# A change to a kernel

A Trainium2 kernel in raw Bass. Each change is traced through the code before it is run; then its result is given, and at the end why.

## The inputs

The reference program's inputs, by name, type and shape:

~~~text
x: float32 [2, 256, 512]
ctx_4096: float32 [2, 512, 512]
L0_attn_Wq: float32 [512, 512]
L0_attn_Wk: float32 [512, 128]
L0_attn_Wv: float32 [512, 128]
L0_attn_Wo: float32 [512, 512]
L0_xattn_Wq: float32 [512, 512]
L0_xattn_bq: float32 [512]
L0_xattn_Wk: float32 [512, 512]
L0_xattn_bk: float32 [512]
L0_ffn_w_gate: float32 [1376, 512]
L0_ffn_w_up: float32 [1376, 512]
L0_ffn_w_down: float32 [512, 1376]
~~~

## The kernel

This version passes the check below. Parts that the changes do not touch are left out, as marked.

~~~python
from contextlib import ExitStack
import numpy as np
import concourse.bass as bass
from concourse import mybir
F32 = mybir.dt.float32
F32R = mybir.dt.float32r
F16 = mybir.dt.float16
BF16 = mybir.dt.bfloat16
ALU = mybir.AluOpType
ACT = mybir.ActivationFunctionType
AX = mybir.AxisListType
P = 128
B, T, D = 2, 256, 512
TT = B * T // P
KD = D // P
HEADS, KV, DH = 32, 8, 16
GROUP = HEADS // KV
NG = B * KV
CTX = 512
PT = CTX // P
INNER = 1376
IT = 11
LAST = INNER - (IT - 1) * P
QK = (HEADS + KV) * DH
QKV = QK + KV * DH
SLOT = 4 * DH
MASKED = -1.0e30
EPS = 1e-5
ROUND = 1.5 * 2.0 ** 23
INTER_SCALE = 1.0 / 16
def inner_rows(it):
    return P if it < IT - 1 else LAST
def decoder_layer(nc, x_d, ctx_d, ctxT_d, wqkv_d, wo_d, xwq_d, xwk_d, bq_d, bk_d,
                  gate_d, up_d, down_d, ident_d, mask_d, rope_d, out_d):
    stack = ExitStack()
    with stack:
        def sb(name, shape, dt=F32, where=stack):
            return where.enter_context(nc.sbuf_tensor(name, shape, dt))
        def sem(name):
            return stack.enter_context(nc.semaphore(name))
# ... lines 41 to 43 left out
        wqkv = sb("wqkv", [P, KD, QKV])
        wo = sb("wo", [P, KD, D])
        xwq = sb("xwq", [P, KD, D])
        xwk = sb("xwk", [P, KD, D])
        amat = sb("amat", [P, KD, D])
        raw = sb("raw", [P, IT * D])
# ... lines 50 to 53 left out
        maskb = sb("maskb", [P, P], BF16)
        maskf = sb("maskf", [P, P])
        rope = sb("rope", [P, 2, 2, DH])
        roped = sb("roped", [P, 2, QK])
        rope_tmp = sb("rope_tmp", [P, QK])
        ubc = sb("ubc", [P, D])
        bqk = sb("bqk", [P, 2, KD])
        bkbc = sb("bkbc", [P, KD, P])
        bqbc = sb("bqbc", [P, KD, P])
        dotp = sb("dotp", [P, 1])
        cvec = sb("cvec", [P, KD + 1])
        vaug = sb("vaug", [P, TT, KV, 2 * DH])
        stat = sb("stat", [P, 2, 6])
        mv = sb("mv", [P, 2, 2])
        veps = sb("veps", [P, 2])
        rstd = sb("rstd", [P, 2])
        neghalf = sb("neghalf", [P, 1])
        ones = sb("ones", [P, P])
        neground = sb("neground", [P, 1])
        mx = sb("mx", [P, 2, 2, GROUP])
        mT = sb("mT", [2 * GROUP, 2, P], F32R)
        oT = sb("oT", [P, 2, T])
        rden = sb("rden", [P, 2, 2, GROUP])
        part = sb("part", [P, 3, 5])
        tot = sb("tot", [P, 3])
        scl = sb("scl", [P, 3])
        inv = sb("inv", [P, 3])
        out_scale = sb("out_scale", [P, 2])
        xr = sb("xr", [P, TT])
        xmx = sb("xmx", [P, TT])
        xnb = sb("xnb", [P, TT])
        xsum = sb("xsum", [P, TT])
        xrs = sb("xrs", [P, TT])
        ctx_tok0 = sb("ctx_tok0", [P, 2, D])
        ctx_tok = [ctx_tok0[:, :, :], xwq[:, 0:2, :]]
        ctx_cols = xwk
        down_q = wqkv[:, :, :].rearrange("p a b -> p (a b)").bitcast(BF16)[:, 0:IT * D]
        early = ExitStack()
        stk = sb("stk", [P, 2, HEADS + KV, 4, DH], F32, early)
        qsT = [sb(f"qsT{b}", [P, HEADS // 2, T], F32R, early) for b in range(B)]
        ksT = sb("ksT", [P, KV // 2, B * T], F32R, early)
        prob = sb("prob", [P, 2, 6 * T], F32, early)
        early.close()
        late = ExitStack()
        ctxT, ctx_n = [None] * B, [None] * B
        ctxT[0] = sb("ctxT0", [P, KD, CTX], F32, late)
        ctx_n[0] = sb("ctx_n0", [P, PT, D], F32, late)
        sb("unused", [P, 2 * (HEADS + KV) * 4 * DH - 2 * KD * CTX], F32, late)
        gT = sb("gT", [P, KD, B * T], F32, late)
        xprob = sb("xprob", [P, 2, CTX], F32, late)
        xprobT = sb("xprobT", [P, 2, PT, P], F32, late)
        ctxT[1] = sb("ctxT1", [P, KD, CTX], F32, late)
        ctx_n[1] = sb("ctx_n1", [P, PT, D], F32, late)
        h_hi = sb("h_hi", [P, KD, B * T], F16, late)
        h_lo = sb("h_lo", [P, KD, B * T], F16, late)
        gate_s = sb("gate_s", [P, 2, T], F32, late)
        inter = sb("inter", [P, 2, T], F32, late)
        in_hi = sb("in_hi", [P, 3, T], F16, late)
        in_lo = sb("in_lo", [P, 3, T], F16, late)
        late.close()
        sb("shared_places", [P, 72 * 256])
        ps = stack.enter_context(nc.psum_tensor("ps", [P, 8, D], F32))
        x_in = [sem(f"x_in{t}") for t in range(TT)]
        ident_in = sem("ident_in")
        wqkv_in = [sem(f"wqkv_in{k}") for k in range(KD)]
        const_in, xw_in, wo_in, raw_in = (
            sem("const_in"), sem("xw_in"), sem("wo_in"), sem("raw_in"))
        ctxT_in, ctx_in = [sem(f"ctxT_in{b}") for b in range(B)], [sem(f"ctx_in{b}") for b in range(B)]
        m_placed = [sem("m_placed0"), sem("m_placed1")]
        out_stored = sem("out_stored")
        consts_set, bkbc_set, stack_set = sem("consts_set"), sem("bkbc_set"), sem("stack_set")
        dot_ready, neground_set = sem("dot_ready"), sem("neground_set")
        var_ready, rstd_ready, xn_ready = sem("var_ready"), sem("rstd_ready"), sem("xn_ready")
        xnT_ps, xnT_sb = sem("xnT_ps"), sem("xnT_sb")
        qkv_ps, rope_read, roped_ready, v_sb = (
            sem("qkv_ps"), sem("rope_read"), sem("roped_ready"), sem("v_sb"))
        hi_ready, lo_ready = sem("hi_ready"), sem("lo_ready")
        stT_ps, stT_act, stT_dve = sem("stT_ps"), sem("stT_act"), sem("stT_dve")
        side_full = [sem(f"side_full{s}") for s in range(4)]
        side_read = [sem(f"side_read{s}") for s in range(4)]
        column_ps, column_read = sem("column_ps"), sem("column_read")
# ... lines 135 to 146 left out
        def bank(n, width=D):
            return ps[:, n, 0:width]
        TILE_BANK = (0, 5, 6, 7)
        def qkv_bank(t):
            return ps[:, 1 + 2 * (t % 2):3 + 2 * (t % 2), :].rearrange("p a b -> p (a b)")
        NST = 5
        def st_bank(s):
            return 5 + s % 3
        def st_evacuated(eng, s):
            if s >= 2 * NST:
                wait_side_read(eng, "st", s)
                return
            if s % 2 == 0:
                eng.wait_ge(stT_act, s // 2 + 1)
            else:
                eng.wait_ge(stT_dve, s // 2 + 1)
        def st_target(s):
            t, n = divmod(s, NST)
            if n < KV // 2:
                return qsT[t // 2][:, 4 * n:4 * n + 4, (t % 2) * P:(t % 2 + 1) * P]
            return ksT[:, 0:4, t * P:(t + 1) * P]
        def group(i):
            b, g = divmod(i, KV)
            return b, g, g // 2, 64 * (g % 2)
        def chunks(w):
            if w < 2:
                return [(P, k * INNER, INNER) for k in range(KD)]
            quarter = (IT - 1) * D // 4
            return [(P, k * quarter, quarter) for k in range(4)] + [(LAST, (IT - 1) * D, D)]
        def tern_target(w):
            return [gate_q[:, :, :].rearrange("p a b -> p (a b)"),
                    up_q[:, :, :].rearrange("p a b -> p (a b)"), down_q][w]
        CH = [0, 4, 8, 13]
        POOL_CHUNKS = [(0, 0), (0, 1), (1, 1)]
        DVE_CHUNKS = [(w, c) for w in range(3) for c in range(len(chunks(w))) if (w, c) not in POOL_CHUNKS]
        def wait_whole(eng, w, c):
            if (w, c) in POOL_CHUNKS:
                eng.wait_ge(pool_whole, POOL_CHUNKS.index((w, c)) + 1)
            else:
                eng.wait_ge(dve_whole, DVE_CHUNKS.index((w, c)) + 1)
        def norm_no(layer, t):
            return t if layer == 0 else TT + 4 * (t // 2) + 2 * (layer - 1) + t % 2
        BESIDE = [
            ([], [], [("pq", 3), ("part", 0)]),
            ([("rot", 3, 0), ("hi", 3, 0)], [("st", 10)], [("pk", 3)]),
            ([("rot", 3, 1), ("hi", 3, 1)], [("st", 11), ("lo", 3, 0)], [("u",), ("whole", 0, 0)]),
            ([("lo", 3, 1), ("st", 12)], [("st", 13)],
             [("a", 0, 0), ("whole", 0, 1), ("tern", 0, 0), ("whole", 0, 2)]),
            ([("st", 14)], [("st", 15)], [("a", 0, 1), ("tern", 0, 1), ("whole", 0, 3)]),
            ([("st", 16), ("tern", 0, 2)], [("st", 17)], [("a", 1, 0), ("tern", 0, 3)]),
            ([("st", 18)], [("st", 19)], [("a", 1, 1)]),
            ([("abs", 1, 0)], [], [("a", 2, 0), ("abs", 1, 1)]),
            ([("abs", 1, 2)], [], [("a", 2, 1), ("abs", 1, 3)]),
            ([("c",)], [], [("a", 3, 0), ("part", 1)]),
            ([], [], [("a", 3, 1), ("whole", 1, 0), ("whole", 1, 1)]),
            ([("tern", 1, 0)], [], [("cc", 0), ("whole", 1, 2), ("whole", 1, 3), ("tern", 1, 1)]),
            ([("cc", 1), ("tern", 1, 2)], [], [("wo", 0), ("tern", 1, 3)]),
            ([("wo", 1)], [], [("n2", 0)]),
            ([("xT", 1, 0), ("n2", 1)], [], [("xT", 1, 1), ("abs", 2, 0)]),
            ([("g", 0, 0), ("abs", 2, 1)], [], [("g", 0, 1), ("abs", 2, 2), ("abs", 2, 3), ("abs", 2, 4)]),
            ([("xs", 0), ("part", 2)], [], [("xs", 1)]),
            ([("xpT", 0), ("whole", 2, 0)], [],
             [("xpT", 1), ("xo", 0), ("whole", 2, 1), ("tern", 2, 0), ("whole", 2, 2)]),
            ([("xo", 1), ("n3", 0), ("tern", 2, 1)], [], [("xT", 2, 0), ("n3", 1), ("whole", 2, 3), ("tern", 2, 2)]),
            ([("whole", 2, 4), ("xT", 2, 1)], [], [("cc", 2), ("tern", 2, 3), ("tern", 2, 4)]),
        ]
        AFTER = [("cc", 3), ("wo", 2),
                 ("ffn", 0), ("wo", 3), ("n2", 2), ("ffn", 1), ("xT", 1, 2), ("n2", 3), ("ffn", 2), ("xT", 1, 3),
                 ("g", 1, 0), ("g", 1, 1), ("ffn", 3), ("xs", 2), ("xs", 3), ("ffn", 4), ("xpT", 2), ("ffn", 5),
                 ("xo", 2), ("xpT", 3), ("ffn", 6), ("n3", 2), ("xo", 3), ("ffn", 7), ("n3", 3), ("xT", 2, 2),
                 ("ffn", 8), ("xT", 2, 3)] + [("ffn", n) for n in range(9, 2 * IT + 1)]
        COLUMN_AT = {2: ("sum", 0), 10: ("sum", 1), 11: ("dot",), 17: ("sum", 2)}
        EARLY = 3
        ST_ON_ACT = (10, 11, 13, 15, 17, 19)
        UP_LOADS, CTX_LOAD, DOWN_LOADS = {4: (0,), 5: (1, 2, 3)}, 8, {10: (0, 1), 11: (2, 3)}
        COLUMNS = sorted(COLUMN_AT)
        def column():
            return ps[:, 2, T:T + 1]
        def column_no(piece):
            return [COLUMN_AT[n] for n in COLUMNS].index(piece) + 1
        def beside(it, slot):
            return BESIDE[it][slot]
        in_bank = ("pq", "pk", "u", "st", "a", "c", "cc", "wo", "xT", "g", "xs", "xpT", "xo")
        SIDE_BANKS = (6, 7, 0, 1)
        side_at, used = {}, [0] * len(SIDE_BANKS)
        def take_banks(pieces, turns):
            for n, piece in enumerate([p for p in pieces if p[0] in in_bank]):
                s = turns[n % len(turns)]
                side_at[piece] = (s, used[s])
                used[s] += 1
        take_banks([p for it in range(NG) for slot in range(3) for p in beside(it, slot)] + beside(NG, 0), (0,))
        take_banks(beside(NG, 1) + beside(NG, 2) + [p for it in range(NG + 1, NG + 4) for slot in range(3)
                                                    for p in beside(it, slot)], (2, 3, 0))
        take_banks(AFTER, (1, 0))
        proj_place = up_q[:, :, :].rearrange("p a b -> p (a b)").bitcast(F32)[:, 0:QK]
        def side_bank(*piece):
            return ps[:, SIDE_BANKS[side_at[piece][0]], :]
        def wait_side(eng, *piece):
            s, n = side_at[piece]
            eng.wait_ge(side_full[s], n + 1)
        def wait_side_read(eng, *piece):
            s, n = side_at[piece]
            eng.wait_ge(side_read[s], n + 1)
        def side_done(*piece):
            return side_read[side_at[piece][0]]
        def whole(eng, unit, w, c):
            if ((w, c) in POOL_CHUNKS) != (unit is nc.gpsimd):
                return
            eng.wait_ge(inv_ready, w + 1)
            rows, at, n = chunks(w)[c]
            v = raw[0:rows, at:at + n]
            unit.tensor_scalar(v, v, inv[0:rows, w:w + 1], ROUND, ALU.mult, ALU.add
                               ).then_inc(pool_whole if unit is nc.gpsimd else dve_whole, 1)
        block = stack.enter_context(nc.Block())
        @block.sync
        def _(sp):
            def load_x(t):
                b, q = divmod(t, 2)
                sp.dma_start(x[:, t, :], x_d[b, q * P:(q + 1) * P, :]).then_inc(x_in[t], 16)
# ... lines 266 to 271 left out
            load_x(3)
            sp.dma_start(xwq[:, :, :], xwq_d.rearrange("(k p) n -> p k n", p=P)).then_inc(xw_in, 16)
            sp.dma_start(xwk[:, :, :], xwk_d.rearrange("(k p) n -> p k n", p=P)).then_inc(xw_in, 16)
            raw_k = raw[:, 0:KD * INNER].rearrange("p (k n) -> p k n", k=KD)
            sp.dma_start(raw_k, gate_d.rearrange("(k p) n -> p k n", p=P)).then_inc(raw_in, 16)
            sp.dma_start(wo[:, :, :], wo_d.rearrange("(k p) n -> p k n", p=P)).then_inc(wo_in, 16)
            def load_context(b):
                sp.dma_start(ctxT[b][:, :, :], ctxT_d[b].rearrange("(k p) n -> p k n", p=P)
                             ).then_inc(ctxT_in[b], 16)
                sp.dma_start(ctx_n[b][:, :, :], ctx_d[b].rearrange("(k p) n -> p k n", p=P)
                             ).then_inc(ctx_in[b], 16)
            def place_maxima(i):
                b, g, gp, base = group(i)
                sp.wait_ge(m_sb, i + 1)
                sp.wait_ge(smax_ps, i + 1)
                for q in range(2):
                    sp.dma_start(qsT[b][base:base + 1, 4 * gp:4 * gp + 4, q * P:(q + 1) * P].bitcast(F32),
                                 mT[GROUP * q:GROUP * q + GROUP, i % 2, :].bitcast(F32)
                                 ).then_inc(m_placed[i % 2], 16)
            for i in range(NG):
                place_maxima(i)
                if i == CTX_LOAD:
                    for n in range(2 * NST, TT * NST):
                        wait_side(sp, "st", n)
                    load_context(0)
                if i in UP_LOADS:
                    for k in UP_LOADS[i]:
                        sp.wait_ge(tern_ready, k + 1)
                        sp.dma_start(raw_k[:, k, :], up_d[k * P:(k + 1) * P, :]).then_inc(raw_in, 16)
                if i in DOWN_LOADS:
                    for k in DOWN_LOADS[i]:
                        sp.wait_ge(tern_ready, CH[1] + k + 1)
                        lo = k * INNER // D
                        hi = min((k + 1) * INNER // D, IT - 1)
                        sp.dma_start(raw[:, lo * D:hi * D].rearrange("p (k n) -> p k n", k=hi - lo),
                                     down_d[lo * P:hi * P, :].rearrange("(k p) n -> p k n", p=P)
                                     ).then_inc(raw_in, 16)
                        if k == KD - 1:
# ... lines 310 to 319 left out
        def _(pool):
# ... lines 321 to 324 left out
            def root(n):
                pool.wait_ge(var_ready, n + 1)
                nc.gpsimd.tensor_tensor(rstd[:, n % 2:n % 2 + 1], veps[:, n % 2:n % 2 + 1],
                                        neghalf[:, :], ALU.pow).then_inc(rstd_ready, 1)
# ... lines 329 to 332 left out
            for s in range(2):
                nc.gpsimd.memset(stk[:, s, HEADS:HEADS + KV, 0, 0:1], -1.0).then_inc(stack_set, 1)
            for n in range(1, TT):
                root(n)
# ... lines 337 to 344 left out
            def side(pieces):
                for piece in pieces:
                    if piece[0] == "whole":
                        whole(pool, nc.gpsimd, *piece[1:])
                    if piece[0] in ("wo", "xo"):
                        root(norm_no(1 if piece[0] == "wo" else 2, piece[1]))
            for it in range(NG + 4):
                i = it - 2
# ... lines 353 to 364 left out
        def _(act):
# ... lines 366 to 369 left out
            def tile_T(t):
                act.wait_ge(xnT_ps, t + 1)
                nc.scalar.copy(xnT[:, :, t * P:(t + 1) * P],
                               bank(TILE_BANK[t]).rearrange("p (k q) -> p k q", k=KD)).then_inc(xnT_sb, 1)
            def heads_high(t, e):
# ... lines 375 to 377 left out
                else:
                    act.wait_ge(stack_set, 4)
                r = roped[:, t % 2, :].rearrange("p (h d) -> p h d", d=DH)
                s = stk[:, t % 2, :, :, :].bitcast(F32R)
                if e == 0:
                    nc.scalar.copy(s[:, 0:HEADS, 1:3, :],
                                   r[:, 0:HEADS, :].unsqueeze(2).broadcast_to([P, HEADS, 2, DH])
                                   ).then_inc(hi_ready, 1)
                else:
                    nc.scalar.copy(s[:, HEADS:, 1:4:2, :],
                                   r[:, HEADS:, :].unsqueeze(2).broadcast_to([P, KV, 2, DH])
                                   ).then_inc(hi_ready, 1)
            def stacks(t):
                for s in range(NST * t, NST * t + NST):
                    if s % 2 == 0:
                        act.wait_ge(stT_ps, s + 1)
                        nc.scalar.copy(st_target(s), bank(st_bank(s)).rearrange("p (a q) -> p a q", a=4)
                                       ).then_inc(stT_act, 1)
            def sum_abs(w, c):
                rows, at, n = chunks(w)[c]
                if c == 0:
                    act.wait_ge(raw_in, 16 * [1, 1 + KD, 2 + 2 * KD][w])
                    if w == 1:
                        act.wait_ge(rope_read, 2 * TT)
                nc.scalar.activation(tern_target(w)[0:rows, at:at + n], raw[0:rows, at:at + n], ACT.Abs,
                                     accum_out=part[0:rows, w, c:c + 1]).then_inc(abs_done, 1)
            def ternary(w, c):
                rows, at, n = chunks(w)[c]
                wait_whole(act, w, c)
                act.wait_ge(abs_done, CH[w + 1])
                act.wait_ge(neground_set, 1)
                nc.scalar.activation(tern_target(w)[0:rows, at:at + n], raw[0:rows, at:at + n], ACT.Sign,
                                     bias=neground[0:rows, :]).then_inc(tern_ready, 1)
            def xattn_prob(t):
                act.wait_ge(xnb_ready, t + 1)
                if t >= 2:
                    wait_side(act, "xpT", t - 2)
                nc.scalar.activation(xprob[:, t % 2, :], side_bank("xs", t), ACT.Exp, bias=xnb[:, t:t + 1],
                                     scale=D ** -0.5, accum_out=xsum[:, t:t + 1]).then_inc(side_done("xs", t), 1)
            def ffn_gate(n):
                it = n % IT
                r = inner_rows(it)
                act.wait_ge(gate_ps, n + 1)
                if n >= 2:
                    act.wait_ge(inter_ready, n - 1)
                nc.scalar.mul(gate_s[0:r, n % 2, :], ps[0:r, 0 + n % 2, 0:T], INTER_SCALE).then_inc(gate_sb, 1)
            def ffn_high(n):
                r = inner_rows(n % IT)
                act.wait_ge(inter_ready, n + 1)
                if n >= 3:
                    act.wait_ge(down_ps, n - 2)
                nc.scalar.copy(in_hi[0:r, n % 3, :], inter[0:r, n % 2, :]).then_inc(in_hi_ready, 1)
            def side(pieces):
                for piece in pieces:
                    kind, arg = piece[0], piece[1:]
                    if kind in ("a", "cc", "g", "xpT"):
                        wait_side(act, *piece)
                    if kind == "a":
                        m, half = arg
                        nc.scalar.copy(amat[:, m, half * T:(half + 1) * T], side_bank(*piece)[:, 0:T]
                                       ).then_inc(side_done(*piece), 1)
                    elif kind == "pq":
                        wait_side(act, *piece)
                        nc.scalar.copy(proj_place[:, 0:D], side_bank(*piece)).then_inc(side_done(*piece), 1)
                    elif kind == "pk":
                        wait_side(act, *piece)
                        nc.scalar.copy(vaug[:, arg[0], :, 0:DH], side_bank(*piece)[:, KV * DH:2 * KV * DH].rearrange(
                            "p (h d) -> p h d", h=KV)).then_inc(v_act, 1)
                        nc.scalar.copy(proj_place[:, D:QK], side_bank(*piece)[:, 0:KV * DH]
                                       ).then_inc(side_done(*piece), 1)
                    elif kind == "u":
                        wait_side(act, *piece)
                        nc.scalar.copy(ubc[:, :], side_bank(*piece)).then_inc(side_done(*piece), 1)
                    elif kind == "hi":
                        heads_high(*arg)
                    elif kind == "st" and arg[0] in ST_ON_ACT:
                        wait_side(act, *piece)
                        nc.scalar.copy(st_target(arg[0]), side_bank(*piece).rearrange("p (a q) -> p a q", a=4)
                                       ).then_inc(side_done(*piece), 1)
                    elif kind == "abs":
                        sum_abs(*arg)
                    elif kind == "tern":
                        ternary(*arg)
                    elif kind == "cc":
                        nc.scalar.copy(ctx_cols[:, :, arg[0] * P:(arg[0] + 1) * P],
                                       side_bank(*piece).rearrange("p (k q) -> p k q", k=KD)
                                       ).then_inc(side_done(*piece), 1)
                    elif kind == "xT":
                        layer, t = arg
                        wait_side(act, *piece)
                        src = side_bank(*piece).rearrange("p (k q) -> p k q", k=KD)
                        if layer == 1:
                            nc.scalar.copy(xnT[:, :, t * P:(t + 1) * P], src).then_inc(side_done(*piece), 1)
                        else:
                            nc.scalar.copy(h_hi[:, :, t * P:(t + 1) * P], src).then_inc(hT_hi, 1)
                    elif kind == "g":
                        b, half = arg
                        for j in range(2):
                            m = 2 * half + j
                            ins = nc.scalar.activation(gT[:, m, b * T:(b + 1) * T],
                                                       side_bank(*piece)[:, j * T:(j + 1) * T],
                                                       ACT.Identity, bias=cvec[:, m:m + 1])
                        ins.then_inc(side_done(*piece), 1)
                    elif kind == "xs":
                        xattn_prob(arg[0])
                    elif kind == "xpT":
                        t = arg[0]
                        if t >= 2:
                            wait_side(act, "xo", t - 2)
                        nc.scalar.copy(xprobT[:, t % 2, :, :], side_bank(*piece).rearrange("p (k q) -> p k q", k=PT)
                                       ).then_inc(side_done(*piece), 1)
                    elif kind == "ffn":
                        if arg[0] < B * IT:
                            ffn_gate(arg[0])
                            ffn_high(arg[0])
            act.wait_ge(consts_set, 3)
            nc.scalar.mul(neground[:, :], neghalf[:, :], 2.0 * ROUND).then_inc(neground_set, 1)
            tile_T(0)
# ... lines 496 to 509 left out
            for it in range(NG + 4):
# ... lines 511 to 519 left out
                if 0 <= i < NG:
                    act.wait_ge(pv_ps, i + 1)
                    if i >= 2:
                        act.wait_ge(oT_ps, i - 1)
                    nc.scalar.copy(oT[:, i % 2, :], bank(7, T)).then_inc(pv_sb, 1)
                side(beside(it, 2))
            side(AFTER)
        @block.vector
        def _(dve):
            steps = [0]
            def link(ins):
                steps[0] += 1
                ins.then_inc(dve_step, 1)
                dve.wait_ge(dve_step, steps[0])
            def tile_of(n):
                return n if n < TT else 2 * ((n - TT) // 4) + n % 2
            def stats(n):
                s = n % 2
                link(nc.vector.bn_stats(stat[:, s, :], x[:, tile_of(n), :]))
                link(nc.vector.bn_aggr(mv[:, s, :], stat[:, s, :]))
                if n >= 2:
                    dve.wait_ge(rstd_ready, n - 1)
                nc.vector.tensor_scalar(veps[:, s:s + 1], mv[:, s, 1:2], EPS, None, ALU.add).then_inc(var_ready, 1)
            def normalise(n, transposed):
                s = n % 2
                dve.wait_ge(rstd_ready, n + 1)
                transposed()
                nc.vector.tensor_scalar(xn[:, s, :], x[:, tile_of(n), :], mv[:, s, 0:1], rstd[:, s:s + 1],
                                        ALU.subtract, ALU.mult).then_inc(xn_ready, 1)
            def rotate(t, e):
                lo, hi = (0, HEADS) if e == 0 else (HEADS, HEADS + KV)
                nh = hi - lo
                if t < EARLY:
                    dve.wait_ge(qkv_ps, 2 * t + e + 1)
                    src = qkv_bank(t)[:, lo * DH:]
                else:
                    name = ("pq" if e == 0 else "pk", t)
                    wait_side_read(dve, *name)
                    src = proj_place[:, lo * DH:hi * DH]
                if t >= 2:
                    dve.wait_ge(hi_ready, 2 * (t - 2) + e + 1)
                to = roped[:, t % 2, lo * DH:hi * DH]
                tmp = rope_tmp[:, lo * DH:hi * DH]
                halves = src[:, 0:nh * DH].rearrange("p (h e d) -> p h e d", e=2, d=DH // 2)
                cos = rope[:, t % 2, 0, :].unsqueeze(1).broadcast_to([P, nh, DH])
                nc.vector.tensor_tensor(to.rearrange("p (h d) -> p h d", d=DH),
                                        src[:, 0:nh * DH].rearrange("p (h d) -> p h d", d=DH), cos, ALU.mult)
                if e == 1 and t < EARLY:
                    nc.vector.tensor_copy(vaug[:, t, :, 0:DH], src[:, nh * DH:nh * DH + KV * DH].rearrange(
                        "p (h d) -> p h d", h=KV)).then_inc(v_sb, 1)
                for half in range(2):
                    sin = rope[:, t % 2, 1, half * 8:half * 8 + 8].unsqueeze(1).broadcast_to([P, nh, DH // 2])
# ... lines 572 to 574 left out
                dve.wait_ge(rope_read, 2 * t + e + 1)
                nc.vector.tensor_tensor(to, to, tmp, ALU.add).then_inc(roped_ready, 1)
            def heads_low(t, e):
                dve.wait_ge(hi_ready, 2 * t + e + 1)
                r = roped[:, t % 2, :].rearrange("p (h d) -> p h d", d=DH)
                s = stk[:, t % 2, :, :, :]
                w = s.bitcast(F32R)
                if e == 0:
                    nc.vector.tensor_tensor(w[:, 0:HEADS, 3, :], r[:, 0:HEADS, :], s[:, 0:HEADS, 1, :],
                                            ALU.subtract).then_inc(lo_ready, 1)
                else:
                    nc.vector.tensor_tensor(w[:, HEADS:, 2, :], r[:, HEADS:, :], s[:, HEADS:, 1, :],
                                            ALU.subtract).then_inc(lo_ready, 1)
            def stacks(t):
                for s in range(NST * t, NST * t + NST):
                    if s % 2 == 1:
                        dve.wait_ge(stT_ps, s + 1)
                        nc.vector.tensor_copy(st_target(s), bank(st_bank(s)).rearrange("p (a q) -> p a q", a=4)
                                              ).then_inc(stT_dve, 1)
# ... lines 594 to 613 left out
            def scale_of(w):
                nc.vector.tensor_scalar(scl[:, w:w + 1], column(), 1.0 / (D * INNER), None,
                                        ALU.mult).then_inc(column_read, 1)
                dve.wait_ge(column_read, column_no(("sum", w)))
                link(nc.vector.tensor_scalar(tot[:, w:w + 1], scl[:, w:w + 1], EPS, None, ALU.add))
                nc.vector.reciprocal(inv[:, w:w + 1], tot[:, w:w + 1]).then_inc(inv_ready, 1)
            def sum_parts(w):
                dve.wait_ge(abs_done, CH[w + 1])
                nc.vector.tensor_reduce(tot[:, w:w + 1], part[:, w, :], AX.X, ALU.add).then_inc(tot_ready, 1)
            def add_self(t):
                wait_side(dve, "wo", t)
                nc.vector.tensor_tensor(x[:, t, :], x[:, t, :], side_bank("wo", t), ALU.add
                                        ).then_inc(side_done("wo", t), 1)
                wait_side_read(dve, "wo", t)
                stats(norm_no(1, t))
            def before(layer, t):
                n = norm_no(layer, t) - 2
                if n >= TT:
                    wait_side(dve, "xT", 1 + (n - TT) % 4 // 2, tile_of(n))
                else:
                    dve.wait_ge(xnT_ps, n + 1)
            def cross_input(t):
                normalise(norm_no(1, t), lambda: before(1, t))
                wait_side_read(dve, "u")
                dve.wait_ge(column_read, column_no(("dot",)))
                dve.wait_ge(xn_ready, norm_no(1, t) + 1)
                link(nc.vector.tensor_tensor_reduce(rope_tmp[:, 0:D], xn[:, norm_no(1, t) % 2, :], ubc[:, :], 1.0,
                                                    0.0, ALU.mult, ALU.add, xr[:, t:t + 1]))
                link(nc.vector.tensor_tensor(xr[:, t:t + 1], xr[:, t:t + 1], cvec[:, KD:KD + 1], ALU.add))
            def x_bias(t):
                c = slice(t, t + 1)
                wait_side(dve, "xs", t)
                link(nc.vector.tensor_reduce(xmx[:, c], side_bank("xs", t), AX.X, ALU.max))
                link(nc.vector.tensor_tensor(xmx[:, c], xmx[:, c], xr[:, c], ALU.add))
                link(nc.vector.tensor_tensor(xnb[:, c], xr[:, c], xmx[:, c], ALU.subtract))
                nc.vector.tensor_scalar(xnb[:, c], xnb[:, c], D ** -0.5, None, ALU.mult).then_inc(xnb_ready, 1)
            def add_cross(t):
                wait_side_read(dve, "xs", t)
                link(nc.vector.reciprocal(xrs[:, t:t + 1], xsum[:, t:t + 1]))
                wait_side(dve, "xo", t)
                nc.vector.scalar_tensor_tensor(out=x[:, t, :], in0=side_bank("xo", t), scalar=xrs[:, t:t + 1],
                                               in1=x[:, t, :], op0=ALU.mult, op1=ALU.add
                                               ).then_inc(side_done("xo", t), 1)
                wait_side_read(dve, "xo", t)
                stats(norm_no(2, t))
            def h_low(t):
                dve.wait_ge(hT_hi, t + 1)
                nc.vector.tensor_tensor(h_lo[:, :, t * P:(t + 1) * P],
                                        side_bank("xT", 2, t).rearrange("p (k q) -> p k q", k=KD),
                                        h_hi[:, :, t * P:(t + 1) * P], ALU.subtract
                                        ).then_inc(side_done("xT", 2, t), 1)
# ... lines 665 to 685 left out
            def take_column(piece):
                dve.wait_ge(column_ps, column_no(piece))
                if piece[0] == "dot":
                    nc.vector.tensor_copy(cvec[:, KD:KD + 1], column()).then_inc(column_read, 1)
                    return
                scale_of(piece[1])
                if piece[1] == 2:
                    link(nc.vector.tensor_tensor(out_scale[:, 0:1], scl[:, 0:1], scl[:, 1:2], ALU.mult))
                    link(nc.vector.tensor_scalar(out_scale[:, 1:2], out_scale[:, 0:1], scl[:, 2:3],
                                                 1.0 / INTER_SCALE, ALU.mult, ALU.mult))
            def side(pieces):
                for piece in pieces:
# ... lines 698 to 718 left out
                    elif kind == "wo":
                        add_self(*arg)
                    elif kind == "n2":
                        cross_input(*arg)
                    elif kind == "xs":
# ... lines 724 to 733 left out
            for it in range(NG + 4):
                i = it - 1
                if 0 <= i < NG:
# ... lines 737 to 739 left out
                    nc.vector.tensor_copy(mT[:, i % 2, :], ps[0:2 * GROUP, 2, 0:P]).then_inc(m_sb, 1)
                if it in COLUMN_AT:
                    take_column(COLUMN_AT[it])
                i = it - 4
                if 0 <= i < NG:
# ... lines 745 to 748 left out
                    for q in range(2):
                        nc.vector.tensor_tensor(
                            ctx_tok[b][:, q, 4 * DH * g:4 * DH * (g + 1)].rearrange("p (h d) -> p h d", d=DH),
                            o[:, q, :, 0:DH],
                            rden[:, i % 2, q, :].unsqueeze(2).broadcast_to([P, GROUP, DH]),
# ... lines 754 to 766 left out
            side(AFTER)
        @block.tensor
        def _(pe):
            def transpose_tile(to, src):
                for k in range(KD):
                    mm = nc.tensor.transpose(to[:, k * P:(k + 1) * P], src[:, k * P:(k + 1) * P], ident[:, :])
                return mm
            def tile_T(t):
                pe.wait_ge(xn_ready, t + 1)
                transpose_tile(bank(TILE_BANK[t]), xn[:, t % 2, :]).then_inc(xnT_ps, 1)
            def project(out, t, e):
                lo, hi = ((0, D), (D, QKV))[e]
                for k in range(KD):
                    if t == 0:
                        pe.wait_ge(wqkv_in[k], 16)
                    mm = nc.tensor.matmul(out, xnT[:, k, t * P:(t + 1) * P], wqkv[:, k, lo:hi],
                                          start=(k == 0), stop=(k == KD - 1))
                return mm
            def stack_T(to, s):
                t = s // NST
                for a in range(4):
                    h = 8 * (s - NST * t) + 2 * a
                    mm = nc.tensor.transpose(to[:, a * P:(a + 1) * P],
                                             stk[:, t % 2, h:h + 2, :, :].rearrange("p h c d -> p (h c d)"),
                                             ident[:, :])
                return mm
            def stacks(t):
                if t == 0:
                    pe.wait_ge(xnT_sb, TT)
                for s in range(NST * t, NST * t + NST):
                    pe.wait_ge(lo_ready, 2 * t + 1 + (s % NST) // (NST - 1))
                    if s >= 3:
                        st_evacuated(pe, s - 3)
                    stack_T(bank(st_bank(s)), s).then_inc(stT_ps, 1)
            def side_products(pieces):
                for piece in pieces:
                    kind, arg = piece[0], piece[1:]
                    if piece in side_at:
                        s, n = side_at[piece]
                        to = side_bank(*piece)
                        if n >= 1:
                            pe.wait_ge(side_read[s], n)
                    if kind in ("u", "a", "c"):
                        pe.wait_ge(xw_in, 32)
                    if kind == "pq":
                        pe.wait_ge(xnT_sb, arg[0] + 1)
                        mm = project(to, arg[0], 0)
                    elif kind == "pk":
                        mm = project(to[:, 0:QKV - D], arg[0], 1)
                    elif kind == "st":
                        n = arg[0]
                        pe.wait_ge(lo_ready, 2 * (n // NST) + 1 + (n % NST) // (NST - 1))
                        mm = stack_T(to, n)
                    elif kind == "a":
                        m, half = arg
                        for k in range(KD):
                            mm = nc.tensor.matmul(to[:, 0:T], xwq[:, k, m * P:(m + 1) * P],
                                                  xwk[:, k, half * T:(half + 1) * T],
                                                  start=(k == 0), stop=(k == KD - 1))
                    elif kind == "u":
                        for k in range(KD):
                            mm = nc.tensor.matmul(to, bkbc[:, k, :], xwq[:, k, :],
                                                  start=(k == 0), stop=(k == KD - 1))
                    elif kind == "c":
                        for k in range(KD):
                            mm = nc.tensor.matmul(to, bqbc[:, k, :], xwk[:, k, :],
                                                  start=(k == 0), stop=(k == KD - 1))
                    elif kind == "cc":
                        t = arg[0]
                        pe.wait_ge(norm_done, 2 * KV * (t // 2 + 1))
                        mm = transpose_tile(to, ctx_tok[t // 2][:, t % 2, :])
                    elif kind == "wo":
                        t = arg[0]
                        wait_side_read(pe, "cc", t)
                        pe.wait_ge(wo_in, 16)
                        for k in range(KD):
                            mm = nc.tensor.matmul(to, ctx_cols[:, k, t * P:(t + 1) * P], wo[:, k, :],
                                                  start=(k == 0), stop=(k == KD - 1))
                    elif kind == "xT":
                        n = norm_no(*arg)
                        pe.wait_ge(xn_ready, n + 1)
                        mm = transpose_tile(to, xn[:, n % 2, :])
                    elif kind == "g":
                        b, half = arg
                        wait_side_read(pe, "xT", 1, 2 * b)
                        wait_side_read(pe, "xT", 1, 2 * b + 1)
                        wait_side_read(pe, "a", KD - 1, 1)
                        wait_side_read(pe, "c")
                        pe.wait_ge(column_read, column_no(("dot",)))
                        for j in range(2):
                            m = 2 * half + j
                            for k in range(KD):
                                mm = nc.tensor.matmul(to[:, j * T:(j + 1) * T], amat[:, k, m * P:(m + 1) * P],
                                                      xnT[:, k, b * T:(b + 1) * T],
                                                      start=(k == 0), stop=(k == KD - 1))
                    elif kind == "xs":
                        t = arg[0]
                        b = t // 2
                        wait_side_read(pe, "g", b, 0)
                        wait_side_read(pe, "g", b, 1)
                        pe.wait_ge(ctxT_in[b], 16)
                        for m in range(KD):
                            mm = nc.tensor.matmul(to, gT[:, m, t * P:(t + 1) * P], ctxT[b][:, m, :],
                                                  start=(m == 0), stop=(m == KD - 1))
                    elif kind == "xpT":
                        t = arg[0]
                        wait_side_read(pe, "xs", t)
                        mm = transpose_tile(to, xprob[:, t % 2, :])
                    elif kind == "xo":
                        t = arg[0]
                        wait_side_read(pe, "xpT", t)
                        pe.wait_ge(ctx_in[t // 2], 16)
                        for k in range(PT):
                            mm = nc.tensor.matmul(to, xprobT[:, t % 2, k, :], ctx_n[t // 2][:, k, :],
                                                  start=(k == 0), stop=(k == PT - 1))
                    elif kind == "ffn":
# ... lines 883 to 887 left out
                    if piece in side_at:
                        mm.then_inc(side_full[s], 1)
            def ffn_up(n):
                b, it = divmod(n, IT)
# ... lines 892 to 904 left out
                for w, where, ready in ((gate_q, 0, gate_ps), (up_q, 2, up_ps)):
                    if n >= 2 and where == 2:
                        pe.wait_ge(inter_ready, n - 1)
                    for k in range(KD):
                        for h in (h_hi, h_lo):
                            mm = nc.tensor.matmul(ps[0:r, where + n % 2, 0:T], w[:, k, cols],
                                                  h[:, k, b * T:(b + 1) * T],
                                                  start=(k == 0 and h is h_hi), stop=(k == KD - 1 and h is h_lo))
                    mm.then_inc(ready, 1)
            def ffn_down(n):
                b, it = divmod(n, IT)
# ... lines 916 to 921 left out
                for q in range(2):
                    for half in (in_hi, in_lo):
                        mm = nc.tensor.matmul(bank(4 + q), half[0:r, n % 3, q * P:(q + 1) * P],
                                              down_q[0:r, it * D:(it + 1) * D],
                                              start=(it == 0 and half is in_hi),
                                              stop=(it == IT - 1 and half is in_lo))
                mm.then_inc(down_ps, 1)
            pe.wait_ge(ident_in, 16)
            tile_T(0)
# ... lines 931 to 938 left out
            pe.wait_ge(v_sb, 1)
            for e, (lo, hi) in enumerate(((0, D), (D, QKV))):
                project(qkv_bank(2)[:, lo:hi], 2, e).then_inc(qkv_ps, 1)
            stacks(1)
            def scores_by_query(i):
                b, g, gp, base = group(i)
                rows = slice(base, base + 64)
                if i == 0:
                    pe.wait_ge(rope_read, 2 * EARLY)
                    pe.wait_ge(v_sb, EARLY)
                if i == KV:
                    pe.wait_ge(v_act, TT - EARLY)
                    for s in range(2 * NST, 4 * NST):
# ... lines 952 to 955 left out
                tri = maskb[:, :].unsqueeze(1)
                nc.tensor.matmul(bank(0).rearrange("p (h k) -> p h k", h=4), identb[:, :],
                                 tri.broadcast_to([P, 4, P]), start=True, stop=False, skip_group_check=True)
                for n in (1, 2):
                    if n == 2 and i >= 1:
                        pe.wait_ge(m_sb, i)
                        if i in COLUMN_AT:
                            pe.wait_ge(column_read, column_no(COLUMN_AT[i]))
                    nc.tensor.matmul(bank(n).rearrange("p (h k) -> p h k", h=2)[:, :, P:2 * P], identb[:, :],
                                     tri.broadcast_to([P, 2, P]), start=True, stop=False, skip_group_check=True)
                for h in range(GROUP):
# ... lines 967 to 969 left out
                for h in range(GROUP):
                    at = P
                    mm = nc.tensor.matmul(ps[:, 1 + h // 2, (h % 2) * T:(h % 2 + 1) * T],
                                          qsT[b][rows, 4 * gp + h, at:at + P], keys,
                                          start=False, stop=True, skip_group_check=True)
                mm.then_inc(smax_ps, 1)
            def maxima_T(i):
                pe.wait_ge(max_done, 2 * (i + 1))
                nc.tensor.transpose(ps[0:2 * GROUP, 2, 0:P], mx[:, i % 2, :, :].rearrange("p q h -> p (q h)"),
                                    ident[:, :]).then_inc(mT_ps, 1)
            def column_sum(piece):
                if piece[0] == "dot":
                    pe.wait_ge(dot_ready, 1)
                    terms = dotp[:, :]
                else:
                    pe.wait_ge(tot_ready, piece[1] + 1)
                    terms = tot[:, piece[1]:piece[1] + 1]
                nc.tensor.matmul(column(), ones[:, :], terms, start=True, stop=True).then_inc(column_ps, 1)
            def scores_by_key(i):
                b, g, gp, base = group(i)
# ... lines 990 to 1000 left out
            def weighted_values(i):
# ... lines 1002 to 1010 left out
                for h in range(GROUP):
                    mm = nc.tensor.matmul(ps[32 * h:32 * h + 32, 7, P:T], vaug[:, 2 * b + 1, g, :],
                                          prob[:, i % 2, 4 * T + h * P:4 * T + (h + 1) * P], start=False,
                                          stop=True, tile_position=(0, 32 * h))
                mm.then_inc(pv_ps, 1)
            def output_T(i):
                pe.wait_ge(pv_sb, i + 1)
                for q in range(2):
                    mm = nc.tensor.transpose(ps[:, 7, T + q * P:T + (q + 1) * P], oT[:, i % 2, q * P:(q + 1) * P],
                                             ident[:, :])
                mm.then_inc(oT_ps, 1)
            pe.wait_ge(bkbc_set, 4)
            pe.wait_ge(consts_set, 3)
# ... lines 1024 to 1044 left out
def kernel(**inputs):
# ... lines 1046 to 1067 left out
    args = [nc.dram_tensor(k, v.shape, F32, kind="ExternalInput").ap() for k, v in arrays.items()]
    out = nc.dram_tensor("out_dram", (B, T, D), F32, kind="ExternalOutput").ap()
# ... lines 1070 to 1073 left out
~~~

## The check

Each version is built for the chip and then run in the instruction-level simulator with its race detector on. The run must end, and the outputs must be finite and agree with the reference within bounds. A version can fail by a data race, a semaphore race, a deadlock, NaN or inf, wrong values, a read of memory that it has not written, or a refusal by the build. The simulator fills memory that was never written with NaN and refuses most reads of bytes that still belong to an earlier tile.

## Change 1, to the kernel above

~~~diff
--- before.py
+++ after.py
@@ -84,9 +84,9 @@
         xnb = sb("xnb", [P, TT])
         xsum = sb("xsum", [P, TT])
         xrs = sb("xrs", [P, TT])
-        ctx_tok0 = sb("ctx_tok0", [P, 2, D])
-        ctx_tok = [ctx_tok0[:, :, :], xwq[:, 0:2, :]]
-        ctx_cols = xwk
+        ctx_tok = [sb("ctx_tok0", [P, 2, D]), None]
+        ctx_cols = [roped[:, :, :].rearrange("p a b -> p (a b)")[:, 0:KD * T].rearrange("p (k q) -> p k q", k=KD),
+                    xwk[:, :, 0:T]]
         down_q = wqkv[:, :, :].rearrange("p a b -> p (a b)").bitcast(BF16)[:, 0:IT * D]
         early = ExitStack()
         stk = sb("stk", [P, 2, HEADS + KV, 4, DH], F32, early)
@@ -98,7 +98,7 @@
         ctxT, ctx_n = [None] * B, [None] * B
         ctxT[0] = sb("ctxT0", [P, KD, CTX], F32, late)
         ctx_n[0] = sb("ctx_n0", [P, PT, D], F32, late)
-        sb("unused", [P, 2 * (HEADS + KV) * 4 * DH - 2 * KD * CTX], F32, late)
+        ctx_tok[1] = sb("ctx_tok1", [P, 2, D], F32, late)
         gT = sb("gT", [P, KD, B * T], F32, late)
         xprob = sb("xprob", [P, 2, CTX], F32, late)
         xprobT = sb("xprobT", [P, 2, PT, P], F32, late)
@@ -188,20 +188,20 @@
             return t if layer == 0 else TT + 4 * (t // 2) + 2 * (layer - 1) + t % 2
         BESIDE = [
             ([], [], [("pq", 3), ("part", 0)]),
-            ([("rot", 3, 0), ("hi", 3, 0)], [("st", 10)], [("pk", 3)]),
-            ([("rot", 3, 1), ("hi", 3, 1)], [("st", 11), ("lo", 3, 0)], [("u",), ("whole", 0, 0)]),
+            ([("rot", 3, 0)], [("st", 10)], [("pk", 3), ("hi", 3, 0)]),
+            ([("rot", 3, 1), ("hi", 3, 1)], [("st", 11), ("lo", 3, 0)], [("a", 0, 0), ("whole", 0, 0)]),
             ([("lo", 3, 1), ("st", 12)], [("st", 13)],
-             [("a", 0, 0), ("whole", 0, 1), ("tern", 0, 0), ("whole", 0, 2)]),
-            ([("st", 14)], [("st", 15)], [("a", 0, 1), ("tern", 0, 1), ("whole", 0, 3)]),
-            ([("st", 16), ("tern", 0, 2)], [("st", 17)], [("a", 1, 0), ("tern", 0, 3)]),
-            ([("st", 18)], [("st", 19)], [("a", 1, 1)]),
-            ([("abs", 1, 0)], [], [("a", 2, 0), ("abs", 1, 1)]),
-            ([("abs", 1, 2)], [], [("a", 2, 1), ("abs", 1, 3)]),
-            ([("c",)], [], [("a", 3, 0), ("part", 1)]),
-            ([], [], [("a", 3, 1), ("whole", 1, 0), ("whole", 1, 1)]),
+             [("a", 0, 1), ("whole", 0, 1), ("tern", 0, 0), ("whole", 0, 2)]),
+            ([("st", 14)], [("st", 15)], [("a", 1, 0), ("tern", 0, 1), ("whole", 0, 3)]),
+            ([("st", 16)], [("st", 17)], [("a", 1, 1), ("tern", 0, 2)]),
+            ([("st", 18)], [("st", 19)], [("a", 2, 0), ("tern", 0, 3)]),
+            ([], [], [("a", 2, 1), ("abs", 1, 0)]),
+            ([("abs", 1, 1)], [], [("a", 3, 0), ("abs", 1, 2)]),
+            ([("abs", 1, 3)], [], [("u",), ("part", 1)]),
+            ([], [], [("c",), ("whole", 1, 0), ("whole", 1, 1)]),
             ([("tern", 1, 0)], [], [("cc", 0), ("whole", 1, 2), ("whole", 1, 3), ("tern", 1, 1)]),
             ([("cc", 1), ("tern", 1, 2)], [], [("wo", 0), ("tern", 1, 3)]),
-            ([("wo", 1)], [], [("n2", 0)]),
+            ([("wo", 1)], [], [("n2", 0), ("a", 3, 1)]),
             ([("xT", 1, 0), ("n2", 1)], [], [("xT", 1, 1), ("abs", 2, 0)]),
             ([("g", 0, 0), ("abs", 2, 1)], [], [("g", 0, 1), ("abs", 2, 2), ("abs", 2, 3), ("abs", 2, 4)]),
             ([("xs", 0), ("part", 2)], [], [("xs", 1)]),
@@ -215,10 +215,10 @@
                  ("g", 1, 0), ("g", 1, 1), ("ffn", 3), ("xs", 2), ("xs", 3), ("ffn", 4), ("xpT", 2), ("ffn", 5),
                  ("xo", 2), ("xpT", 3), ("ffn", 6), ("n3", 2), ("xo", 3), ("ffn", 7), ("n3", 3), ("xT", 2, 2),
                  ("ffn", 8), ("xT", 2, 3)] + [("ffn", n) for n in range(9, 2 * IT + 1)]
-        COLUMN_AT = {2: ("sum", 0), 10: ("sum", 1), 11: ("dot",), 17: ("sum", 2)}
+        COLUMN_AT = {2: ("sum", 0), 11: ("sum", 1), 12: ("dot",), 17: ("sum", 2)}
         EARLY = 3
         ST_ON_ACT = (10, 11, 13, 15, 17, 19)
-        UP_LOADS, CTX_LOAD, DOWN_LOADS = {4: (0,), 5: (1, 2, 3)}, 8, {10: (0, 1), 11: (2, 3)}
+        UP_LOADS, CTX_LOAD, DOWN_LOADS = {5: (0, 1), 6: (2, 3)}, 8, {11: (0, 1), 12: (2, 3)}
         COLUMNS = sorted(COLUMN_AT)
         def column():
             return ps[:, 2, T:T + 1]
@@ -459,7 +459,7 @@
                     elif kind == "tern":
                         ternary(*arg)
                     elif kind == "cc":
-                        nc.scalar.copy(ctx_cols[:, :, arg[0] * P:(arg[0] + 1) * P],
+                        nc.scalar.copy(ctx_cols[arg[0] // 2][:, :, arg[0] % 2 * P:(arg[0] % 2 + 1) * P],
                                        side_bank(*piece).rearrange("p (k q) -> p k q", k=KD)
                                        ).then_inc(side_done(*piece), 1)
                     elif kind == "xT":
@@ -840,7 +840,7 @@
                         wait_side_read(pe, "cc", t)
                         pe.wait_ge(wo_in, 16)
                         for k in range(KD):
-                            mm = nc.tensor.matmul(to, ctx_cols[:, k, t * P:(t + 1) * P], wo[:, k, :],
+                            mm = nc.tensor.matmul(to, ctx_cols[t // 2][:, k, t % 2 * P:(t % 2 + 1) * P], wo[:, k, :],
                                                   start=(k == 0), stop=(k == KD - 1))
                     elif kind == "xT":
                         n = norm_no(*arg)
~~~

### Trace

1. Hunks in order.
 - `ctx_tok` becomes a list of the `ctx_tok0` tensor and a later entry. `ctx_cols` becomes a list of a view of `roped` and `xwk[:, :, 0:T]`.
 - The filler `unused` is replaced by `ctx_tok1`, [P, 2, D] F32, in the late area over `stk`.
 - BESIDE moves `hi 3 0`, the `a` pieces, `u`, `c`, some `tern 0` and `abs 1` pieces. `a 3 1` goes to (13, slot 2).
 - COLUMN_AT: sum 1 moves from 10 to 11, dot from 11 to 12. UP_LOADS becomes {5: (0,1), 6: (2,3)}, DOWN_LOADS {11: (0,1), 12: (2,3)}.
 - The ACT `cc` copy and the PE `wo` matmul index the new list.

2. Space and shapes. `unused` held 2*40*4*16 - 2*4*512 = 5120 - 4096 = 1024 floats. `ctx_tok1` holds 2*512 = 1024 floats, so `gT` keeps its offset. `roped` flattened has 2*640 = 1280 floats, and the view takes KD*T = 1024 of them. Its column ranges for t = 0, 1 are 0:128 and 128:256 of 256. For t = 2, 3 the `xwk` view has the same ranges. The operands are F32 in SBUF, as before. This closes.

3. Does `ctx_tok1` overwrite live `stk` bytes? It covers floats 4096 to 5119 of the shared place, which is slot 1 of `stk`, heads 24 to 39. The last readers of slot 1 are the transposes `st 15` to `st 19`, the last at (6, 1) on PE. DVE writes `ctx_tok[1]` from i = 8, at it = 12, with values that come out of PE's later products. PE matmuls complete in program order by the Trainium skill's TensorE page, so a result of group 8 puts `st 19` behind it. The lines with the exact DVE wait are left out, but the data come through PE. `load_context(0)` fills floats 0 to 4095 only, so it does not touch `ctx_tok1`. No fault seen.

4. Does `cc 0` overwrite `roped` too early? Its last readers are `heads_high(3, 1)` on ACT and `heads_low(3, 1)` on DVE at (3, 0). PE's `st` pieces wait `lo_ready` up to 2*3+1+1 = 8, and PE issues `cc 0` at (11, 2) after them. ACT copies only after `wait_side(act, "cc", 0)`. The chain DVE, PE, ACT orders it.

5. `xwk` and `xwq` with `a 3 1` now at (13, 2). It reads `xwk[:, :, 256:512]` and `xwq[:, :, 384:512]`. In the old layout `ctx_tok[1]` sat in `xwq[:, 0:2, :]` and would be written from it = 12. Now neither `cc 0`, `cc 1` nor `ctx_tok[1]` lands there. The first write to `xwk` is `cc 2` at (19, 2), and PE issues that transpose after `c` and every `a`. The `g` product at (15, 0) waits `wait_side_read(pe, "a", KD - 1, 1)`, which is piece `a 3 1`, issued earlier. `side_at` turns are counted from the same list, so bank 0 turns stay consistent.

6. `hi 3 0` after `pk 3`. ACT at it 1 slot 2 copies `pk`, then runs `heads_high(3, 0)`, whose input comes from DVE's `rot 3 0` at slot 0. That rotation needs `pq 3` read, done by ACT at (0, 2), and `hi_ready` >= 3 from tile 1. `lo 3 0` at (2, 1) waits `hi_ready` >= 7, which ACT gives at (1, 2). Part of `heads_high` is left out, but the printed waits show no cycle.

7. Loads. Tern of weight 0 is now at (3,2), (4,2), (5,2), (6,2). SP at i = 5 waits `tern_ready` 1 and 2, at i = 6 waits 3 and 4. All come at or before the same iteration of ACT, and SP has already placed the maxima of i = 6. `abs 1 0` at (7, 2) waits `raw_in` >= 16*5. `abs 1 3` is at (9, 0), and `part 1` at (9, 2) waits `abs_done` >= CH[2] = 8. These close. For DOWN_LOADS, SP waits 5 and 6 at i = 11 against `tern 1 0` (11,0) and `tern 1 1` (11,2), so the order is sound if those terns run.

8. COLUMN_AT against its consumers. `inv_ready` rises only in `scale_of(w)`, called from `take_column`. DVE runs it under `if it in COLUMN_AT`. New values: w = 0 at it 2, w = 1 at it 11, w = 2 at it 17. The consumers of w = 1 are `whole 1 0` and `whole 1 1`, and the new row 10 is `([], [], [("c",), ("whole", 1, 0), ("whole", 1, 1)])`. Who runs `whole 1 0`? POOL_CHUNKS is (0,0), (0,1), (1,1), so chunk (1,0) belongs to DVE. `whole` begins with `eng.wait_ge(inv_ready, w + 1)`, here 2.

9. Which comes first on DVE? After it = 2 `inv_ready` is 1. At it = 10 the test `it in COLUMN_AT` is false. The pieces of row 10 slot 2 then include `whole 1 0`, waiting for 2. The increment to 2 is `nc.vector.reciprocal(inv[:, 1:2], ...)` in it = 11, on the same in-order queue. Before the change it = 10 took the column first and the wait passed. So DVE waits on its own later instruction.

10. Could DVE visit slot 2 of row 10 only after the column of it = 11? The `side(beside(...))` calls of the DVE loop are left out. ACT's printed call is `side(beside(it, 2))` at the end of its iteration. For w = 2, `whole 2 0` stands at (17, 0) with the column at 17, so slot 0 follows `take_column` in one iteration, which fits `side(beside(it, slot))` after the printed `if it in COLUMN_AT`. A lag of one row for slot 2 alone is not shown by any printed line. Pool's `whole 1 1` waits for the same value at its row 10.

11. Dot. `c` at (10, 2) precedes the dot column at 12. `n2 0` at (13, 2) waits `column_read` for dot and the read of `u`, placed at (9, 2). Both precede it, and `COLUMNS` stays in the order sum 0, sum 1, dot, sum 2. No second fault here.

12. Weighing. The new aliases over `roped`, `xwk` and `stk` are ordered through PE. The sum 1 column was moved to 11 while the DVE chunk that needs its reciprocal stays in row 10. This self-wait does not depend on the schedule, so the run is forecast to stall in iteration 10, with the other engines stopping behind DVE. The remaining doubt is the unprinted position of the DVE slot calls.

Verdict before the run: it deadlocks (chance of passing: 13 in 100).

### Result

The version deadlocked.

~~~text
DeadlockException: Deadlock detected!
simulate(): machine quiescent with 18 timeline(s) still parked — deadlock:
  core 0 I-126: parked on SemWait { wait: SyncWait { sync_type: semaphore, id: 153, ant_name: Some("m_sb"), wait_mode: sem_ge_imm, wait_value: Some(11), wait_reg: None }, receive_overhead_ns: 0 }
  core 0 I-1993: parked on SemWait { wait: SyncWait { sync_type: semaphore, id: 153, ant_name: Some("m_sb"), wait_mode: sem_ge_imm, wait_value: Some(11), wait_reg: None }, receive_overhead_ns: 12 }
  core 0 I-227: parked on SemWait { wait: SyncWait { sync_type: semaphore, id: 162, ant_name: Some("inv_ready"), wait_mode: sem_ge_imm, wait_value: Some(2), wait_reg: None }, receive_overhead_ns: 35 }
[cut]
~~~

## Trying a fix

Steps 8 and 9 found it. `inv_ready` at `wait_value` 2 is the wait of row 10; `m_sb` at 11 needs DVE's iteration 11, never reached. The list is cut. The sum 1 column must return to 10, since `part 1` is already at row 9; dot stays at 12.

~~~diff
--- before.py
+++ after.py
@@ -216,5 +216,5 @@
                  ("xo", 2), ("xpT", 3), ("ffn", 6), ("n3", 2), ("xo", 3), ("ffn", 7), ("n3", 3), ("xT", 2, 2),
                  ("ffn", 8), ("xT", 2, 3)] + [("ffn", n) for n in range(9, 2 * IT + 1)]
-        COLUMN_AT = {2: ("sum", 0), 11: ("sum", 1), 12: ("dot",), 17: ("sum", 2)}
+        COLUMN_AT = {2: ("sum", 0), 10: ("sum", 1), 12: ("dot",), 17: ("sum", 2)}
         EARLY = 3
         ST_ON_ACT = (10, 11, 13, 15, 17, 19)
~~~

At iteration 10 `take_column` raises `inv_ready` to 2 before `whole 1 0` waits for it. Its sum needs `abs 1 3` at (9, 0) and `part 1` at (9, 2), both earlier, and the column order is unchanged. Dot at 12 still follows `c` at (10, 2). The risk is a second fault in the new aliases or the moved loads, hidden until now; the printed waits order them, so a pass is likely. Chance of passing: 88 in 100.

The patched version passed the check.

The pass confirms that the sum 1 column at 10 suffices beside dot at 12; the patched version was not run on a chip. It cures the fault and gives up only the move of that one column. The new aliases, piece rows and load keys stay. They passed together, so none is proven alone. The other place to mend would be rows 10 and 11, whose `whole 1` and `tern 1` pieces would likely have to move later.

## Why change 1 failed

The rule is that where an in-order queue waits for an increment that only it makes, it must issue that increment before the wait. It comes from the code, where only `scale_of` raises `inv_ready`, and from the Trainium skill's PSUM page, which states that VectorE's queue is strict FIFO. Before the change, `10: ("sum", 1)` put the increment ahead of the row's pieces. The waits are in the program, so a chip would hang too (not run).

The trace in hindsight. The forecast was right, and by the real cause; steps 8 and 9 decided it. Recounted, two statements fall short. Step 5 speaks of bank 0 turns; the turns of these pieces are those of side 0, which `SIDE_BANKS` puts in PSUM bank 6, and its conclusion stands. Step 8 names only `whole 1 0` and `whole 1 1` as the consumers of w = 1, but row 11 also holds `("whole", 1, 2)` and `("whole", 1, 3)`, which wait for the same value. They stand in the iteration of the moved column, so the forecast does not change. Step 10 rested on the left-out `side` calls of the vector loop, inferred from ACT's printed call and from `("whole", 2, 0)` at row 17. The message and the pass of the patched version bear the inference out. Step 3 rested partly on a left-out DVE wait and step 6 on left-out lines of `heads_high`, so the remark before the last run that the printed waits order the aliases and loads claims too much. The patched version keeps both `ctx_tok1` and that placement of `("hi", 3, 0)`. The trace named no second fault, and the run of the patched version showed none.

To carry over. When a schedule table moves the step that produces a value, compare its new iteration with every table row whose pieces wait for that value, first those on the producer's own in-order queue.
